# A change to a kernel

A Trainium2 kernel in raw Bass. Each change is traced through the code before it is run; then its result is given, and at the end why.

## The kernel

This version passes the check below. Parts that the changes do not touch are left out, as marked.

~~~python
import numpy as np
from contextlib import ExitStack
import concourse.bass as bass
from concourse import mybir
F32 = mybir.dt.float32
F32R = mybir.dt.float32r
BF16 = mybir.dt.bfloat16
I32 = mybir.dt.int32
U32 = mybir.dt.uint32
ALU = mybir.AluOpType
ACT = mybir.ActivationFunctionType
AX = mybir.AxisListType
P = 128
D = 512
H = 4
C = D // H
KC = D // P
# ... lines 18 to 20 left out
SLOPE = 0.2
EPS = 1e-5
# ... lines 23 to 34 stand in the diff
ZR = 3
GT = 4
# ... lines 37 to 40 left out
def pipeline(n, steps):
    for k in range(-max(a for _, a in steps), n):
        for step, ahead in steps:
            if 0 <= k + ahead < n:
                step(k + ahead)
def need(eng, sem, value):
    if value > 0:
        eng.wait_ge(sem, value)
def chunks(ap):
    return ap.rearrange("p (c n) -> p c n", c=KC)
def heads(ap):
    return ap.rearrange("p (h c) -> p h c", h=H)
def bcast(row):
    return row.rearrange("(a d) -> a d", a=1).to_broadcast([P, row.shape[0]])
def as_row(row):
    return row.rearrange("(a d) -> a d", a=1)
# ... lines 57 to 63 stand in the diff
                pool.sem_clear(q)
def group(nc, c, name, products, **rings):
    s = {p: c.enter_context(nc.semaphore(f"{name}_{p}")) for p in products.split()}
    for p, n in rings.items():
        s[p] = [c.enter_context(nc.semaphore(f"{name}_{p}{u}")) for u in range(n)]
    c.callback(lambda: clear(nc, [q for v in s.values() for q in (v if type(v) is list else [v])]))
    return s
def build(nc, x, xT, xT_rest, src, dst, w, out):
    N, E = x.shape[0], src.shape[0]
    n_tiles = -(-N // P)
# ... lines 74 to 80 stand in the diff
    rows = [nc.dram_tensor(f"rows{l}", [N, 2, D], F32, kind="Internal") for l in range(2)]
    touched = [nc.dram_tensor(f"touched{l}", [P * T, D], F32, kind="Internal") for l in range(2)]
    ordered = nc.dram_tensor("ordered", [P * T + T, 2], I32, kind="Internal")
    trails = [nc.dram_tensor(f"trails{l}", [P, 2 * H], F32, kind="Internal") for l in range(2)]
    nT_table = nc.dram_tensor("nT_table", [-(-n_tiles // GT), P, KC, GT * P], F32, kind="Internal")
    with ctx:
# ... lines 87 to 89 left out
        g["ident"] = sb("ident", [P, P])
# ... lines 91 to 93 left out
        g["whi"], g["wlo"] = sb("whi", [P, KC, D], F32R), sb("wlo", [P, KC, D], F32R)
        g["node_slot"] = sb("node_slot", [P, n_tiles], I32)
        g["gathered"] = [ctx.enter_context(nc.semaphore(f"gathered{u}")) for u in range(R)]
        g["gathered_before"] = [0] * R
        g["w_added"] = [ctx.enter_context(nc.semaphore(f"w_added{u}")) for u in range(WR // 2)]
        for k in ("pads_stored", "dst_all_loaded", "scattered", "window_loaded", "row_fetched", "join_stored"):
            g[k] = ctx.enter_context(nc.semaphore(k))
        g["banks"] = [ctx.enter_context(nc.psum_tensor(f"bank{i}", [P, D], F32)) for i in range(8)]
        with ExitStack() as gnn:
            def sb(name, shape, dt=F32):
                return gnn.enter_context(nc.sbuf_tensor(name, shape, dt))
            g["wr"] = sb("wr", [P, KC, D])
            g["att"] = [sb(f"v_att{l}", [P, D]) for l in range(2)]
            g["shift"] = [sb(f"v_shift{l}", [P, D]) for l in range(2)]
            g["bias_ones"] = sb("bias_ones", [33, P], F32R)
# ... lines 109 to 116 stand in the diff
            transform_first(nc, g)
            edge_pass(nc, 0, g)
            transform_second(nc, g)
            edge_pass(nc, 1, g)
        with ExitStack() as c:
            def sb(name, shape, dt=F32):
                return c.enter_context(nc.sbuf_tensor(name, shape, dt))
# ... lines 124 to 132 left out
def transform_first(nc, g):
    N, E, T, w = g["N"], g["E"], g["T"], g["w"]
    n_tiles, n_full, n_rest = g["n_tiles"], g["n_full"], g["n_rest"]
    e_full, e_rest, e_tiles = g["e_full"], g["e_rest"], g["e_tiles"]
    x, xT, xT_rest, table, ordered = g["x"], g["xT"], g["xT_rest"], g["rows"][0], g["ordered"]
    ident, ident16, earlier, eps = (g[k] for k in ("ident", "ident16", "earlier", "eps"))
    whi, wlo, banks, node_slot = g["whi"], g["wlo"], g["banks"], g["node_slot"]
# ... lines 140 to 155 left out
    with ExitStack() as c:
        def sb(name, shape, dt=F32):
            return c.enter_context(nc.sbuf_tensor(name, shape, dt))
# ... lines 159 to 173 left out
        before = sb("before", [P, P])
# ... lines 175 to 187 left out
        s = group(nc, c, "t0", "wl_loaded w_mean w_centred w_high w_low wr_loaded vectors_loaded att_loaded edges_loaded "
                  "zeroed masks edge_digits paired chain stats aggregated scale inverted offset normed high low "
# ... lines 190 to 196 stand in the diff
            def load(t):
# ... lines 198 to 207 left out
            def store(t):
                r, u = size(t), t % DR
                sp.wait_ge(s["normed"], t + 1)
                sp.wait_ge(s["left"], t + 1)
                sp.dma_start(table[t * P:t * P + r, :, :], row[0:r, u, :, :]).then_inc(s["stored"][u], 16)
# ... lines 213 to 216 left out
        def _(pool):
# ... lines 218 to 298 left out
        def _(dve):
            linked = 0
            def link(ins):
                nonlocal linked
                linked += 1
                ins.then_inc(s["chain"], 1)
                dve.wait_ge(s["chain"], linked)
# ... lines 306 to 318 left out
            dve.tensor_tensor(wlo[:, :, :], wl[:, :, :], whi[:, :, :].bitcast(F32), ALU.subtract).then_inc(s["w_low"], 1)
# ... lines 320 to 376 left out
            def rank(t):
# ... lines 378 to 380 left out
                j, side, step = edge_tile(i), i % 2, i // 2
# ... lines 382 to 390 left out
                dve.tensor_tensor(offset[:, side, (step + 1) % 2, :], offset[:, side, step % 2, :], psJ[side], ALU.add).then_inc(s["running"], 1)
# ... lines 392 to 394 left out
            def derive(t):
# ... lines 396 to 402 stand in the diff
                link(dve.tensor_scalar(g["dst_row"][:, :], dest[:, 1:T + 1], float(N - 1), None, ALU.min))
                dve.tensor_copy(tail[:, :], dest[:, T:T + 1].to_broadcast([P, P])).then_inc(s["tail_spread"], 1)
                dve.tensor_tensor(unlike[:, :], dest[:, 1:T + 1], dest[:, 2:T + 2], ALU.not_equal)
                link(dve.tensor_tensor(same[:, :], dest[:, 1:T + 1], dest[:, 0:T], ALU.is_equal))
# ... lines 407 to 418 stand in the diff
                link(dve.tensor_tensor(inside[:, :], first_end[:, :], count[:, 0:T], ALU.mult))
                link(dve.tensor_reduce(ends_f[:, :], inside[:, :], AX.X, ALU.add))
# ... lines 421 to 428 left out
        def _(pe):
# ... lines 430 to 434 left out
            pe.wait_ge(s["w_low"], 1)
# ... lines 436 to 465 left out
            def look_up(t):
                i = t - RANK
                if 0 <= i < e_tiles:
                    j, side, step = edge_tile(i), i % 2, i // 2
# ... lines 470 to 473 left out
                    pe.matmul(psJ[side], of_lo[0:r, j, :], of_hi[0:r, j, :], start=True, stop=True).then_inc(s["looked_up"], 1)
            def tails_across(t):
                if t == DERIVE:
                    pe.wait_ge(s["tail_spread"], 1)
                    pe.transpose(psO[:, 0:P], tail[:, :], ident[:, :]).then_inc(s["tail_row"], 1)
            pipeline(n_tiles, [(digits_across, 6), (look_up, 4), (multiply, 2), (histogram, 0), (offset_sums, 0), (tails_across, 0)])
def edge_pass(nc, layer, g):
    T, w = g["T"], g["w"]
# ... lines 482 to 523 stand in the diff
                  stored=AR)
        got, got0 = g["gathered"], list(g["gathered_before"])
# ... lines 526 to 548 stand in the diff
        @block.gpsimd
        def _(pool):
# ... lines 551 to 559 stand in the diff
                    return
                b, n = t // 2 * 2 % WR, t % 2 + 1
                pool.wait_ge(s["weighted"], t + 1)
                pool.dma_start(w1[:, b:b + n, :], w2[:, b:b + n, :], accum_op=ALU.add).then_inc(w_added[b // 2], 16)
# ... lines 564 to 573 stand in the diff
            pool.indirect_dma_start(first_row, None, touched[:, :],
# ... lines 575 to 577 left out
            pool.indirect_dma_start(touched[:, :], bass.IndirectOffsetOnAxis(g["join_row"][:, 0:1].bitcast(U32), 0),
                                    joined, None, bounds_check=P * T - 1, oob_is_err=False).then_inc(g["join_stored"], 16)
# ... lines 580 to 617 stand in the diff
            def link(ins):
                nonlocal linked
                linked += 1
# ... lines 621 to 641 stand in the diff
                dve.scalar_tensor_tensor(z[:, b, :, :], z[:, b, :, :], SLOPE, z[:, b, :, :], ALU.mult, ALU.max).then_inc(s["leaky"], 1)
# ... lines 643 to 752 stand in the diff
                                         ALU.mult)
# ... lines 754 to 760 left out
        def _(pe):
            def transposes(t):
                u = t % R
# ... lines 764 to 770 stand in the diff
                pe.wait_ge(s["featT"], t + 1)
# ... lines 772 to 774 left out
                if t == 0:
                    pe.wait_ge(s["ready"], 1)
                pe.matmul(psR[b][:, :], bias_ones[:, :], root_bias[:, :], start=False, stop=True).then_inc(s["root"], 1)
# ... lines 778 to 781 left out
            last.then_inc(s["share_T"], 1)
            pe.wait_ge(s["share_copied"], 1)
            pe.wait_ge(s["summed"], T)
            for h in range(H):
# ... lines 786 to 793 stand in the diff
                            bounds_check=P * g["T"] - 1, oob_is_err=False).then_inc(sem, 16)
def transform_second(nc, g):
    N, w = g["N"], g["w"]
    n_tiles, n_full, n_rest = g["n_tiles"], g["n_full"], g["n_rest"]
    before, table = g["rows"][0], g["rows"][1]
    ident, whi, wlo, banks = g["ident"], g["whi"], g["wlo"], g["banks"]
    psT, psL = banks[0:3], banks[3:6]
    def size(t):
        return P if t < n_full else n_rest
    with ExitStack() as c:
        def sb(name, shape, dt=F32):
            return c.enter_context(nc.sbuf_tensor(name, shape, dt))
# ... lines 806 to 810 left out
        s = group(nc, c, "t1", "vectors_loaded shifted wr_loaded negative exps features transposed high low multiplied left",
                  loaded=VR, stored=VR)
# ... lines 813 to 819 stand in the diff
                r, u = size(t), t % VR
                need(sp, s["features"], t - VR + 1)
                sp.dma_start(vin[0:r, u, :], before[t * P:t * P + r, 1, :]).then_inc(s["loaded"][u], 16)
            def store(t):
                r, u = size(t), t % VR
                sp.wait_ge(s["left"], t + 1)
                sp.dma_start(table[t * P:t * P + r, :, :], row[0:r, u, :, :]).then_inc(s["stored"][u], 16)
# ... lines 827 to 830 left out
        def _(pool):
# ... lines 832 to 837 left out
        def _(act):
            act.dma_start(g["shift"][1][:, :], bcast(w["bl1"])).then_inc(s["vectors_loaded"], 16)
            act.dma_start(add_bias[:, :], bcast(w["bias1"])).then_inc(s["vectors_loaded"], 16)
            act.dma_start(g["wr"][:, :, :], weight_view(w["Wr1"])).then_inc(s["wr_loaded"], 16)
            def exps(t):
                r, b = size(t), t % 4
                act.wait_ge(s["negative"], t + 1)
                act.activation(mn[0:r, b, :], mn[0:r, b, :], ACT.Exp).then_inc(s["exps"], 1)
# ... lines 846 to 896 left out
    for cc in range(KC):
        pe.matmul(ps, hi[:, cc, :], whi[:, cc, :], start=(cc == 0), stop=False)
        pe.matmul(ps, hi[:, cc, :], wlo[:, cc, :], start=False, stop=False)
        last = pe.matmul(ps, lo[:, cc, :], whi[:, cc, :], start=False, stop=(cc == KC - 1))
    return last
def gate(nc, g, inputs):
    N, w, x = g["N"], g["w"], g["x"]
    n_tiles, n_full, n_rest = g["n_tiles"], g["n_full"], g["n_rest"]
    before, out, nT_table = g["rows"][1], g["out"], g["nT_table"]
    ident, whi, wlo, banks, eps = (g[k] for k in ("ident", "whi", "wlo", "banks", "eps"))
    psT, psG, psN = banks[0:3], banks[3:7], banks[7]
# ... lines 908 to 912 left out
    with ExitStack() as c:
        def sb(name, shape, dt=F32):
            return c.enter_context(nc.sbuf_tensor(name, shape, dt))
# ... lines 916 to 919 left out
        nT = sb("g_nT", [P, 2, KC, GT * P])
# ... lines 921 to 927 left out
        s = group(nc, c, "g", "b_loaded x1 stats aggregated scale inverted offset normed transposed high low multiplied units "
                  "summed weights_set norms_loaded norm_merged norms shifted", loaded=GX, stored=OR, stored_T=2)
# ... lines 930 to 936 stand in the diff
                r, u = size(t), t % GX
# ... lines 938 to 940 left out
            def store(t):
                r, u = size(t), t % OR
                sp.wait_ge(s["shifted"], t + 1)
                sp.dma_start(out[t * P:t * P + r, :], shifted[0:r, u, :]).then_inc(s["stored"][u], 16)
            def store_T(t):
                q, last = divmod(t, GT)
                if last == GT - 1 or t == n_tiles - 1:
                    n = width(q)
                    sp.wait_ge(s["high"], t + 1)
                    sp.dma_start(nT_table[q, :, :, 0:n], nT[:, q % 2, :, 0:n]).then_inc(s["stored_T"][q % 2], 16)
# ... lines 951 to 957 left out
        def _(pool):
# ... lines 959 to 1040 left out
            dve.tensor_reduce(unit_sum[:, :], unit_sums[:, :, :], AX.X, ALU.add).then_inc(s["summed"], 1)
# ... lines 1042 to 1070 left out
def merge_inputs(nc, c, w, g):
    w1m, b1m = g["w1m"], g["b1m"]
    def sb(name, shape):
        return c.enter_context(nc.sbuf_tensor(name, shape, F32))
# ... lines 1075 to 1084 left out
    def load(sp):
        for cc in range(KC):
# ... lines 1087 to 1097 left out
        sp.dma_start(gfc2b[:, :], bcast(w["gfc2_b"])).then_inc(loaded, 16)
    return dict(tv1=tv1, w2m=w2m, tv2=tv2, tvb1=tvb1, gfc2T=gfc2T, gfc2b=gfc2b, norm_rows=norm_rows, load=load,
                loaded=loaded, all_loaded=16 * loads)
def merge(nc, g, inputs):
# ... lines 1102 to 1105 left out
    with ExitStack() as c:
        def sb(name, shape):
            return c.enter_context(nc.sbuf_tensor(name, shape, F32))
# ... lines 1109 to 1111 left out
        gv = sb("gv", [P, NE])
        spread_s = c.enter_context(nc.semaphore("mean_spread"))
# ... lines 1114 to 1120 stand in the diff
        @block.tensor
        def _(pe):
# ... lines 1123 to 1129 left out
        def _(dve):
            n = 0
            def link(ins):
                nonlocal n
                n += 1
                ins.then_inc(chain, 1)
                dve.wait_ge(chain, n)
# ... lines 1137 to 1140 left out
            dve.tensor_copy(spread[:, :, :], mean[:, :].unsqueeze(2).to_broadcast([P, KC, P])).then_inc(spread_s, 1)
# ... lines 1142 to 1153 left out
def ffn(nc, out, g):
    N, nT_table = g["N"], g["nT_table"]
    n_tiles, n_full, n_rest = g["n_tiles"], g["n_full"], g["n_rest"]
    lng, ident, eps, banks = g["ln_g"], g["ident"], g["eps"], g["banks"]
    w1m, w2parts, b1m, hidden = g["w1m"], g["w2parts"], g["b1m"], g["hidden"]
    psH, psO = banks[0:2], banks[2:7]
    groups, FO, LEAD = -(-n_tiles // GT), 5, 10
# ... lines 1161 to 1167 left out
    with ExitStack() as c:
        def sb(name, shape):
            return c.enter_context(nc.sbuf_tensor("f_" + name, shape, F32))
        nT = sb("nT", [P, 5, KC, GT * P])
        full = sb("units_full", [2 * F, 2, GT * P])
        y = sb("y", [P, FY, D])
        st6, mv = sb("st6", [P, 2, 6]), sb("mv", [P, MR, 2])
# ... lines 1175 to 1181 stand in the diff
                def step(q):
                    n, u = width(q), q % 5
                    need(sp, s["second"], (q - 4) * GT)
                    sp.dma_start(nT[:, u, :, 0:n], nT_table[q, :, :, 0:n]).then_inc(s["loaded_T"][u], 16)
# ... lines 1186 to 1188 left out
        def _(pool):
# ... lines 1190 to 1197 left out
        def _(dve):
            def low_units(t):
                def step(q):
                    n, b, low = width(q), q % 2, slice(F, 2 * F)
                    dve.wait_ge(s["units"], q + 1)
                    dve.tensor_scalar(full[low, b, 0:n], psH[b][low, 0:n], b1m[low, 0:1], 0.0, ALU.add, ALU.max).then_inc(s["full"], 1)
                    dve.wait_ge(s["full"], q + 1)
                    dve.tensor_tensor(hidden[low, b, 0:n], full[low, b, 0:n], hidden[low, b, 0:n].bitcast(F32),
                                      ALU.subtract).then_inc(s["hidden"], 1)
# ... lines 1207 to 1228 left out
                def step(q):
                    n, b = width(q), q % 2
                    act.wait_ge(s["first"], q + 1)
                    need(act, s["second"], (q - 1) * GT)
                    act.activation(hidden[0:3 * F, b, 0:n], psH[b][0:3 * F, 0:n], ACT.Relu, bias=b1m[:, 0:1]).then_inc(s["units"], 1)
# ... lines 1234 to 1248 left out
                def step(q):
                    n, b, u = width(q), q % 2, q % 5
                    pe.wait_ge(s["loaded_T"][u], 16 * (q // 5 + 1))
                    need(pe, s["hidden"], q - 1)
                    for cc in range(KC):
                        last = pe.matmul(psH[b][0:3 * F, 0:n], w1m[:, cc, :, :].rearrange("p a f -> p (a f)"), nT[:, u, cc, 0:n],
                                         start=(cc == 0), stop=(cc == KC - 1))
                    last.then_inc(s["first"], 1)
# ... lines 1257 to 1270 left out
    flat = {
        "x": a["x"], "src": a["src"], "dst": a["dst"],
        "gfc1T": np.asarray(a["L0_ffn_gfc1_w"]).T, "gfc1_b": np.asarray(a["L0_ffn_gfc1_b"]).reshape(KC, P).T,
        "gfc2T": np.asarray(a["L0_ffn_gfc2_w"]).T, "gfc2_b": a["L0_ffn_gfc2_b"],
        "W1T": np.asarray(a["L0_ffn_W1"]).T, "b1": a["L0_ffn_b1"],
        "W2T": np.asarray(a["L0_ffn_W2"]).T, "b2": a["L0_ffn_b2"],
# ... lines 1277 to 1301 left out
~~~

## The check

Each version is built for the chip and then run in the instruction-level simulator with its race detector on. The run must end, and the outputs must be finite and agree with the reference within bounds. A version can fail by a data race, a semaphore race, a deadlock, NaN or inf, wrong values, a read of memory that it has not written, or a refusal by the build. The simulator fills memory that was never written with NaN and refuses most reads of bytes that still belong to an earlier tile. The race detector takes semaphore waits and drains, with what follows from them, as order. Queue order serves between TensorE's matmuls and transposes, except in the row-tile case below; on another engine it does not order a compute instruction's write after an earlier compute instruction's read, whatever the distance. It also counts as data races, when nothing orders them, two engines on one PSUM bank and 32-partition quadrant, reads included; two matmuls from different row tiles of one tiling mode into one bank and quadrant; and two Pool instructions in which different Q7 cores both read or both write the same 16 partitions, the cores being counted from each operand's start partition. A wait on an engine's compute instruction covers its earlier compute instructions. Most reads of SBUF or PSUM bytes last written under another tensor's name are refused, padding included.

## Change 1, to the kernel above

~~~diff
--- before.py
+++ after.py
@@ -23,12 +23,15 @@
 MERGE = 0.03
 BIG = 1e30
 SKIP = 32768.0
-G = 5
-R = 14
+G = 10
+LAST = (5, 4)
+CATCH = 30
+LEAD = 6
+R = 18
+OWN, SRC = 0, 1
 XR = 8
 TR = 4
 DR = 5
-SR = 4
 MR = 8
 AR = 6
 WR = 6
@@ -57,7 +60,7 @@
 def weight_view(w):
     return w.rearrange("(c p) n -> p c n", p=P)
 def clear(nc, semaphores):
-    with nc.Block() as block:
+    with nc.Block(no_gpsimd_drain=True) as block:
         @block.gpsimd
         def _(pool):
             for q in semaphores:
@@ -74,7 +77,8 @@
     n_full, n_rest = divmod(N, P)
     e_full, e_rest = divmod(E, P)
     e_tiles = e_full + (e_rest > 0)
-    T = -(-(e_tiles) // G) * G
+    T = e_tiles
+    W = T + len(group_sizes(T))
     ctx = ExitStack()
     def sb(name, shape, dt=F32):
         return ctx.enter_context(nc.sbuf_tensor(name, shape, dt))
@@ -109,8 +113,7 @@
             g["src_row"], g["dst_row"] = sb("src_row", [P, T], I32), sb("dst_row", [P, T], I32)
             for k in ("same", "gap", "start_gap", "first_end"):
                 g[k] = sb(k, [P, T])
-            for k in ("same4", "gap4", "gap4_back"):
-                g[k] = sb(k, [P, T // G, H, G])
+            g["same_w"], g["gap_w"] = sb("same_w", [P, H * W]), sb("gap_w", [P, H * W + 1])
             g["joins"] = sb("joins", [P, P])
             g["no_join"] = sb("no_join", [P, 1])
             g["join_row"] = sb("join_row", [P, 1], I32)
@@ -190,7 +193,7 @@
                   "multiplied left one_hots hist hist_copied sums base base_ready slots digit_T digit_copied looked_up counted "
                   "valued running placed tail_spread tail_row",
                   loaded=XR, loaded_T=TR, stored=DR)
-        block = c.enter_context(nc.Block())
+        block = c.enter_context(nc.Block(no_gpsimd_drain=True))
         @block.sync
         def _(sp):
             sp.dma_start(wl[:, :, :], weight_view(w["Wl0"])).then_inc(s["wl_loaded"], 16)
@@ -396,7 +399,10 @@
                 if t != DERIVE:
                     return
                 same, gap, start_gap, first_end = (g[k] for k in ("same", "gap", "start_gap", "first_end"))
-                same4, gap4, gap4_back = (g[k] for k in ("same4", "gap4", "gap4_back"))
+                same_w, gap_w = g["same_w"], g["gap_w"]
+                W = T + len(group_sizes(T))
+                link(dve.memset(same_w[:, :], 0.0))
+                dve.memset(gap_w[:, H * W:], -BIG)
                 dve.wait_ge(g["window_loaded"], 32)
                 dve.tensor_scalar(g["src_row"][:, :], window[:, 1:T + 1, 1], 2, 1, ALU.mult, ALU.add)
                 link(dve.tensor_copy(dest[:, :], window[:, :, 0]))
@@ -407,12 +413,14 @@
                 dve.tensor_scalar(gap[:, :], same[:, :], -1.0, BIG, ALU.add, ALU.mult)
                 dve.tensor_scalar(start_gap[:, :], same[:, :], -BIG, None, ALU.mult)
                 dve.tensor_tensor_scan(inside[:, :], same[:, :], same[:, :], 1.0, ALU.mult, ALU.mult)
-                link(dve.tensor_copy(same4[:, :, :, :], same[:, :].rearrange("p (c g) -> p c g", g=G).unsqueeze(2)
-                                     .to_broadcast([P, T // G, H, G])))
-                link(dve.memset(same4[:, :, :, 0:1], 0.0))
-                link(dve.tensor_scalar(gap4[:, :, :, :], same4[:, :, :, :], -1.0, BIG, ALU.add, ALU.mult))
-                dve.tensor_copy(gap4_back[:, :, :, 0:G - 1], gap4[:, :, :, 1:G])
-                dve.memset(gap4_back[:, :, :, G - 1:G], -BIG)
+                a, at = 0, 0
+                for n in group_sizes(T):
+                    part = heads(same_w[:, a:a + H * (n + 1)])
+                    dve.memset(part[:, :, 1:2], 1.0)
+                    last = dve.tensor_copy(part[:, :, 2:], same[:, at + 1:at + n].unsqueeze(1).to_broadcast([P, H, n - 1]))
+                    a, at = a + H * (n + 1), at + n
+                link(last)
+                link(dve.tensor_scalar(gap_w[:, 0:H * W], same_w[:, :], -1.0, BIG, ALU.add, ALU.mult))
                 link(dve.tensor_tensor(first_end[:, :], inside[:, :], unlike[:, :], ALU.mult))
                 link(dve.tensor_reduce(g["no_join"][:, :], first_end[:, :], AX.X, ALU.add))
                 link(dve.tensor_scalar(g["no_join"][:, :], g["no_join"][:, :], -1.0, 1.0, ALU.mult, ALU.add))
@@ -482,42 +490,65 @@
     table, touched, trails = g["rows"][layer], g["touched"][layer], g["trails"][layer]
     att, wr, bias_ones = g["att"][layer], g["wr"], g["bias_ones"]
     same, gap, start_gap, first_end = (g[k] for k in ("same", "gap", "start_gap", "first_end"))
-    same4, gap4, gap4_back = (g[k] for k in ("same4", "gap4", "gap4_back"))
+    same_w, gap_w = g["same_w"], g["gap_w"]
     ident, banks, whi, wlo = g["ident"], g["banks"], g["whi"], g["wlo"]
     psT, psR, psW, psA = banks[0:2], banks[2:4], banks[4], banks[5]
     halves = table[:, :, :].rearrange("n a d -> (n a) d")
     whole = table[:, :, :].rearrange("n a d -> n (a d)")
     places = touched[:, :].rearrange("(p t) d -> p t d", p=P)
-    N, NC = g["N"], T // G
     following = "Wl1" if layer == 0 else "gfc1T"
+    sizes = group_sizes(T)
+    first = [sum(sizes[:i]) for i in range(len(sizes))]
+    group_of = [i for i, n in enumerate(sizes) for _ in range(n)]
+    NC, W = len(sizes), T + len(sizes)
+    top_size = max(sizes)
+    def span(i):
+        a = H * (first[i] + i)
+        return a, a + H * (sizes[i] + 1)
+    def columns(buf, i):
+        a, b = span(i)
+        return heads(buf[:, a:b])
+    def columns2(buf, i):
+        a, b = span(i)
+        return buf[:, :, a:b].rearrange("p a (h n) -> p a h n", h=H)
+    def back(buf, a, b):
+        return buf[:, a:b][:, ::-1]
+    def share_of(buf, side, t, h):
+        i = group_of[t]
+        q = span(i)[0] + h * (sizes[i] + 1) + 1 + t - first[i]
+        return buf[:, side, q:q + 1]
+    def is_last(t):
+        return t == T - 1 or group_of[t + 1] != group_of[t]
+    weigh_at = []
+    for t in range(T):
+        i = group_of[t]
+        ready = first[i] + sizes[i] + 1
+        weigh_at.append(max(ready, weigh_at[-1] + (0 if t % 2 and t > T - CATCH else 1)) if t else ready)
+    steps = weigh_at[-1] + 5
+    def due(k, at, late):
+        return [t for t in range(T) if at[t] + late == k]
     with ExitStack() as c:
         def sb(name, shape, dt=F32):
             return c.enter_context(nc.sbuf_tensor(f"{name}_e{layer}", shape, dt))
-        vs, nv = sb("vs", [P, R, D]), sb("nv", [P, R, 2, D])
+        ring = sb("ring", [P, R, 3, D])
         nT = sb("nT", [P, 2, KC, P])
         z = sb("z", [P, ZR, 2, D])
         w1, w2 = sb("w1", [P, WR, D]), sb("w2", [P, WR, D])
         acc = sb("acc", [P, AR, D])
-        raw = sb("raw", [P, KC, D])
-        brow = sb("brow", [33, 2, D])
         root_bias = sb("root_bias", [33, D], F32R)
-        lg = sb("lg", [P, 2, 2, H, G])
-        peak = sb("peak", [P, 2, H, G])
-        top = sb("top", [P, NC, H, G])
-        ex = sb("ex", [P, 2, 2 * H * G + H])
-        part, inv = sb("part", [P, 2, H, G]), sb("inv", [P, H, G])
-        carry = sb("carry", [P, H])
-        total = sb("total", [P, NC, H, G])
-        picked = sb("picked", [P, 2, NC, H, G])
-        picked2 = sb("picked2", [P, 2, NC, H])
-        mine = sb("mine", [P, 2, H])
+        lg = sb("lg", [P, 2, H * W])
+        top, total = sb("top", [P, H * W]), sb("total", [P, H * W])
+        peak, inv = (sb(k, [P, H * (top_size + 1)]) for k in ("peak", "inv"))
+        picked2 = sb("picked2", [P, 2, H])
         trail = sb("trail", [P, 2, H])
-        others = sb("others", [P, P, 2, H])
-        share = sb("share", [P, H, P])
-        weigh_s = sb("weigh_s", [P, H, P])
-        share_T = sb("share_T", [P, H, P])
         best, gain, sums, scale4 = (sb(k, [P, H]) for k in ("best", "gain", "sums", "scale4"))
+        raw = w1[:, 0:KC, :]
+        brow = w2[0:33, 0:2, :]
         first_row, joined = w1[:, 0, :], w1[:, 1, :]
+        others = z[:, 0, :, :].rearrange("p a d -> p (a d)").rearrange("p (q b h) -> p q b h", q=P, b=2)
+        share, weigh_s = heads(z[:, 1, 0, :]), heads(z[:, 1, 1, :])
+        share_T = heads(z[:, 2, 0, :])
+        picked = nT[:, :, :, :].rearrange("p b c n -> p (b c n)")[:, 0:2 * H * T].rearrange("p (a h t) -> p a h t", a=2, h=H)
         s = group(nc, c, f"e{layer}", "w_loaded w_high w_low b_loaded chain ready transposed featT root z leaky product product_own logit "
                   "bottom exps shares weighted summed trail_set trail_stored others_loaded "
                   "share_exps share_sums share_in share_T share_copied shared joined cleared",
@@ -526,23 +557,27 @@
         w_added, w0 = g["w_added"], [layer * 16 * len(range(2 * u, T, WR)) for u in range(WR // 2)]
         for t in range(T):
             g["gathered_before"][t % R] += 32
-        block = c.enter_context(nc.Block())
+        block = c.enter_context(nc.Block(no_gpsimd_drain=True))
+        late = [t for t in range(T) if weigh_at[t] + 3 >= T]
         @block.sync
         def _(sp):
             for q in (0, 32):
                 sp.dma_start(brow[q:q + 1, 0, :], as_row(w[f"br{layer}"])).then_inc(s["b_loaded"], 16)
                 sp.dma_start(brow[q:q + 1, 1, :], as_row(w[f"bias{layer}"])).then_inc(s["b_loaded"], 16)
-            sp.dma_start(raw[:, :, :], weight_view(w[following])).then_inc(s["w_loaded"], 16)
+            sp.dma_start(raw, weight_view(w[following])).then_inc(s["w_loaded"], 16)
             def store(t):
                 u = t % AR
                 sp.wait_ge(s["summed"], t + 1)
                 sp.dma_start(places[:, t, :], acc[:, u, :]).then_inc(s["stored"][u], 16)
-            pipeline(T, [(store, 0)])
-            sp.wait_ge(s["trail_set"], 2)
-            sp.dma_start(trails[:, :], trail[:, :, :].rearrange("p a h -> p (a h)")).then_inc(s["trail_stored"], 16)
-            sp.wait_ge(s["trail_stored"], 16)
-            sp.dma_start(others[:, :, :, :].rearrange("p q a h -> p (q a h)"),
-                         bcast(trails[:, :].rearrange("q a -> (q a)"))).then_inc(s["others_loaded"], 16)
+            for t in range(T):
+                if t == late[0]:
+                    sp.wait_ge(s["trail_set"], 2)
+                    sp.dma_start(trails[:, :], trail[:, :, :].rearrange("p a h -> p (a h)")).then_inc(s["trail_stored"], 16)
+                if t == late[1]:
+                    sp.wait_ge(s["trail_stored"], 16)
+                    sp.dma_start(others.rearrange("p q a h -> p (q a h)"),
+                                 bcast(trails[:, :].rearrange("q a -> (q a)"))).then_inc(s["others_loaded"], 16)
+                store(t)
             sp.wait_ge(s["others_loaded"], 16)
             for u in range(AR):
                 sp.wait_ge(s["stored"][u], 16 * len(range(u, T, AR)))
@@ -551,9 +586,9 @@
             def gather(t):
                 u = t % R
                 need(pool, s["weighted"], t - R + 1)
-                pool.indirect_dma_start(nv[:, u, :, :].rearrange("p a d -> p (a d)"), None, whole,
+                pool.indirect_dma_start(ring[:, u, 0:2, :].rearrange("p a d -> p (a d)"), None, whole,
                                         bass.IndirectOffsetOnAxis(g["dst_row"][:, t:t + 1].bitcast(U32), 0)).then_inc(got[u], 16)
-                pool.indirect_dma_start(vs[:, u, :], None, halves,
+                pool.indirect_dma_start(ring[:, u, 2, :], None, halves,
                                         bass.IndirectOffsetOnAxis(g["src_row"][:, t:t + 1].bitcast(U32), 0)).then_inc(got[u], 16)
             def add_own(t):
                 if t % 2 == 0 and t < T - 1:
@@ -564,10 +599,14 @@
             def product_own(t):
                 b = t % ZR
                 pool.wait_ge(s["leaky"], t + 1)
-                pool.tensor_tensor(z[:, b, 1, :], z[:, b, 1, :], att[:, :], ALU.mult).then_inc(s["product_own"], 1)
-            pipeline(T + G + 2, [(lambda t: product_own(t) if t < T else None, 1),
-                                 (lambda t: add_own(t - G - 2) if t > G + 1 else None, 0),
-                                 (lambda t: gather(t) if t < T else None, 7)])
+                pool.tensor_tensor(z[:, b, 0, :], z[:, b, 0, :], att[:, :], ALU.mult).then_inc(s["product_own"], 1)
+            for k in range(-LEAD, steps):
+                if 0 <= k + 1 < T:
+                    product_own(k + 1)
+                for t in due(k, weigh_at, 1):
+                    add_own(t)
+                if 0 <= k + LEAD < T:
+                    gather(k + LEAD)
             pool.wait_ge(s["cleared"], 1)
             for u in range(AR):
                 pool.wait_ge(s["stored"][u], 16 * len(range(u, T, AR)))
@@ -580,38 +619,40 @@
             pool.wait_ge(g["join_stored"], 16 * (layer + 1))
         @block.scalar
         def _(act):
+            act.wait_ge(s["w_loaded"], 16)
+            act.copy(whi[:, :, :], raw).then_inc(s["w_high"], 1)
             def copy_transposed(t):
                 act.wait_ge(s["transposed"], t + 1)
                 need(act, s["root"], t - 1)
                 act.copy(nT[:, t % 2, :, :], chunks(psT[t % 2][:, :])).then_inc(s["featT"], 1)
             def exps(t):
-                i, last = divmod(t, G)
-                if last != G - 1:
+                if not is_last(t):
                     return
+                i = group_of[t]
+                a, b = span(i)
                 act.wait_ge(s["bottom"], i + 1)
-                act.activation(ex[:, i % 2, :], ex[:, i % 2, :], ACT.Exp).then_inc(s["exps"], 1)
+                act.activation(lg[:, :, a:b], lg[:, :, a:b], ACT.Exp).then_inc(s["exps"], 1)
             def weigh(t):
-                i, u, b = t // G, t % R, t % WR
-                probs = ex[:, i % 2, 0:2 * H * G].rearrange("p (a h g) -> p a h g", a=2, h=H)
+                i, u, b = group_of[t], t % R, t % WR
                 act.wait_ge(s["shares"], i + 1)
                 need(act, s["summed"], t - WR + 1)
                 for h in range(H):
-                    act.activation(w1[:, b, h * C:(h + 1) * C], vs[:, u, h * C:(h + 1) * C], ACT.Copy,
-                                   scale=probs[:, 0, h, t % G:t % G + 1])
+                    act.activation(w1[:, b, h * C:(h + 1) * C], ring[:, u, 2, h * C:(h + 1) * C], ACT.Copy, scale=share_of(lg, SRC, t, h))
                 for h in range(H):
-                    last = act.activation(w2[:, b, h * C:(h + 1) * C], nv[:, u, 1, h * C:(h + 1) * C], ACT.Copy,
-                                          scale=probs[:, 1, h, t % G:t % G + 1])
+                    last = act.activation(w2[:, b, h * C:(h + 1) * C], ring[:, u, 1, h * C:(h + 1) * C], ACT.Copy, scale=share_of(lg, OWN, t, h))
                 last.then_inc(s["weighted"], 1)
-            pipeline(T + G + 1, [(lambda t: copy_transposed(t) if t < T else None, 4),
-                                 (lambda t: weigh(t - G - 1) if 0 <= t - G - 1 < T else None, 0),
-                                 (lambda t: exps(t) if t < T else None, 0)])
-            act.wait_ge(s["w_loaded"], 16)
-            act.copy(whi[:, :, :], raw[:, :, :]).then_inc(s["w_high"], 1)
+            for k in range(-4, steps):
+                if 0 <= k + 4 < T:
+                    copy_transposed(k + 4)
+                for t in due(k, weigh_at, 0):
+                    weigh(t)
+                if 0 <= k < T:
+                    exps(k)
             act.wait_ge(s["share_in"], 1)
-            act.activation(share[:, :, :], share[:, :, :], ACT.Exp).then_inc(s["share_exps"], 1)
+            act.activation(share, share, ACT.Exp).then_inc(s["share_exps"], 1)
             act.activation(gain[:, :], gain[:, :], ACT.Exp).then_inc(s["share_exps"], 1)
             act.wait_ge(s["share_T"], 1)
-            act.copy(share_T[:, :, :], heads(psW[:, :])).then_inc(s["share_copied"], 1)
+            act.copy(share_T, heads(psW[:, :])).then_inc(s["share_copied"], 1)
         @block.vector
         def _(dve):
             linked = 0
@@ -621,21 +662,24 @@
                 ins.then_inc(s["chain"], 1)
                 dve.wait_ge(s["chain"], linked)
             link(dve.memset(root_bias[:, :].bitcast(F32), 0.0))
+            dve.memset(lg[:, :, :], -BIG)
             dve.wait_ge(s["b_loaded"], 64)
             for q in (0, 32):
-                dve.tensor_tensor(brow[q:q + 1, 0, :], brow[q:q + 1, 0, :], brow[q:q + 1, 1, :], ALU.subtract)
-            link(dve.memset(carry[:, :], 0.0))
+                last = dve.tensor_tensor(brow[q:q + 1, 0, :], brow[q:q + 1, 0, :], brow[q:q + 1, 1, :], ALU.subtract)
+            link(last)
             for q in (0, 32):
                 link(dve.tensor_copy(root_bias[q:q + 1, :], brow[q:q + 1, 0, :]))
             dve.tensor_tensor(root_bias[32:33, :], brow[32:33, 0, :], root_bias[32:33, :].bitcast(F32),
                               ALU.subtract).then_inc(s["ready"], 1)
+            dve.wait_ge(s["w_high"], 1)
+            dve.tensor_tensor(wlo[:, :, :], raw, whi[:, :, :].bitcast(F32), ALU.subtract).then_inc(s["w_low"], 1)
             def pair_sums(t):
                 u, b = t % R, t % ZR
                 dve.wait_ge(got[u], got0[u] + 32 * (t // R + 1))
                 dve.wait_ge(s["root"], t + 1)
                 need(dve, s["logit"], t - ZR + 1)
-                dve.tensor_tensor(z[:, b, 0, :], psR[t % 2][:, :], vs[:, u, :], ALU.add)
-                dve.tensor_tensor(z[:, b, 1, :], psR[t % 2][:, :], nv[:, u, 1, :], ALU.add).then_inc(s["z"], 1)
+                dve.tensor_tensor(z[:, b, :, :], psR[t % 2][:, :].unsqueeze(1).to_broadcast([P, 2, D]), ring[:, u, 1:3, :],
+                                  ALU.add).then_inc(s["z"], 1)
             def leaky(t):
                 b = t % ZR
                 dve.wait_ge(s["z"], t + 1)
@@ -643,110 +687,107 @@
             def product(t):
                 b = t % ZR
                 dve.wait_ge(s["leaky"], t + 1)
-                dve.tensor_tensor(z[:, b, 0, :], z[:, b, 0, :], att[:, :], ALU.mult).then_inc(s["product"], 1)
+                dve.tensor_tensor(z[:, b, 1, :], z[:, b, 1, :], att[:, :], ALU.mult).then_inc(s["product"], 1)
             def logits(t):
-                b, i = t % ZR, t // G
+                b, i = t % ZR, group_of[t]
                 dve.wait_ge(s["product"], t + 1)
                 dve.wait_ge(s["product_own"], t + 1)
-                dve.tensor_reduce(lg[:, i % 2, :, :, t % G], z[:, b, :, :].rearrange("p a (h c) -> p a h c", h=H), AX.X,
+                dve.tensor_reduce(columns2(lg, i)[:, :, :, t - first[i] + 1], z[:, b, :, :].rearrange("p a (h c) -> p a h c", h=H), AX.X,
                                   ALU.add).then_inc(s["logit"], 1)
             def peaks(t):
-                i, last = divmod(t, G)
-                if last != G - 1:
+                if not is_last(t):
                     return
-                b, at = i % 2, i * G
-                l, m, e = lg[:, b, :, :, :], peak[:, b, :, :], ex[:, b, :]
-                factor = e[:, 2 * H * G:]
+                i = group_of[t]
+                at, n = first[i], sizes[i]
+                a, b = span(i)
+                l, m = columns2(lg, i), peak[:, 0:b - a]
                 dve.wait_ge(s["logit"], t + 1)
-                link(dve.tensor_tensor(l[:, 1, :, :], l[:, 1, :, :], start_gap[:, at:at + G].unsqueeze(1).to_broadcast([P, H, G]),
+                if i:
+                    dve.tensor_scalar(l[:, SRC, :, 0], columns(top, i - 1)[:, :, sizes[i - 1]], gap[:, at:at + 1], None, ALU.add)
+                link(dve.tensor_tensor(l[:, OWN, :, 1:], l[:, OWN, :, 1:], start_gap[:, at:at + n].unsqueeze(1).to_broadcast([P, H, n]),
                                        ALU.add))
-                link(dve.tensor_tensor(m, l[:, 0, :, :], l[:, 1, :, :], ALU.max))
+                link(dve.tensor_tensor(m, lg[:, OWN, a:b], lg[:, SRC, a:b], ALU.max))
+                link(dve.tensor_tensor_scan(m, gap_w[:, a:b], m, -BIG, ALU.add, ALU.max))
+                link(dve.tensor_tensor_scan(back(top, a, b), back(gap_w, a + 1, b + 1), m[:, ::-1], -BIG, ALU.add, ALU.max))
+                dve.tensor_tensor(lg[:, :, a:b], lg[:, :, a:b], top[:, a:b].unsqueeze(1).to_broadcast([P, 2, b - a]),
+                                  ALU.subtract).then_inc(s["bottom"], 1)
+            def sums_up(t):
+                if not is_last(t):
+                    return
+                i = group_of[t]
+                a, b = span(i)
+                q, v = peak[:, 0:b - a], inv[:, 0:b - a]
+                carry = columns2(lg, i)[:, SRC, :, 0]
+                dve.wait_ge(s["exps"], i + 1)
                 if i:
-                    link(dve.scalar_tensor_tensor(m[:, :, 0], top[:, i - 1, :, G - 1], gap[:, at:at + 1], m[:, :, 0],
-                                                  ALU.add, ALU.max))
-                link(dve.tensor_tensor_scan(flat(m), flat(gap4[:, i, :, :]), flat(m), -BIG, ALU.add, ALU.max))
-                link(dve.tensor_tensor_scan(flat(top[:, i, :, :])[:, ::-1], flat(gap4_back[:, i, :, :])[:, ::-1], flat(m)[:, ::-1],
-                                            -BIG, ALU.add, ALU.max))
-                need(dve, s["weighted"], t - 2 * G + 1)
-                dve.tensor_tensor(e[:, 0:2 * H * G].rearrange("p (a n) -> p a n", a=2), l.rearrange("p a h g -> p a (h g)"),
-                                  flat(top[:, i, :, :]).unsqueeze(1).to_broadcast([P, 2, H * G]), ALU.subtract)
-                if i:
-                    dve.scalar_tensor_tensor(factor, top[:, i - 1, :, G - 1], gap[:, at:at + 1], top[:, i, :, 0],
-                                             ALU.add, ALU.subtract).then_inc(s["bottom"], 1)
-                else:
-                    dve.memset(factor, -BIG).then_inc(s["bottom"], 1)
-            def sums_up(t):
-                i, last = divmod(t, G)
-                if last != G - 1:
-                    return
-                b = i % 2
-                e, q = ex[:, b, :], part[:, b, :, :]
-                dve.wait_ge(s["exps"], i + 1)
-                link(dve.tensor_tensor(flat(q), e[:, 0:H * G], e[:, H * G:2 * H * G], ALU.add))
-                if i:
-                    link(dve.tensor_tensor(carry[:, :], total[:, i - 1, :, G - 1], e[:, 2 * H * G:], ALU.mult))
-                    link(dve.tensor_tensor(q[:, :, 0], q[:, :, 0], carry[:, :], ALU.add))
-                link(dve.tensor_tensor_scan(flat(total[:, i, :, :]), flat(same4[:, i, :, :]), flat(q), 0.0, ALU.mult, ALU.add))
-                link(dve.tensor_tensor_scan(flat(inv)[:, ::-1], flat(gap4_back[:, i, :, :])[:, ::-1], flat(total[:, i, :, :])[:, ::-1],
-                                            -BIG, ALU.add, ALU.max))
-                link(dve.reciprocal(inv[:, :, :], inv[:, :, :]))
-                if i:
-                    dve.tensor_tensor(e[:, 2 * H * G:], carry[:, :], inv[:, :, 0], ALU.mult)
-                dve.tensor_tensor(e[:, 0:2 * H * G].rearrange("p (a n) -> p a n", a=2), e[:, 0:2 * H * G].rearrange("p (a n) -> p a n", a=2),
-                                  flat(inv).unsqueeze(1).to_broadcast([P, 2, H * G]), ALU.mult).then_inc(s["shares"], 1)
+                    link(dve.tensor_tensor(carry, carry, columns(total, i - 1)[:, :, sizes[i - 1]], ALU.mult))
+                link(dve.tensor_tensor(q, lg[:, OWN, a:b], lg[:, SRC, a:b], ALU.add))
+                link(dve.tensor_tensor_scan(total[:, a:b], same_w[:, a:b], q, 0.0, ALU.mult, ALU.add))
+                link(dve.tensor_tensor_scan(v[:, ::-1], back(gap_w, a + 1, b + 1), back(total, a, b), -BIG, ALU.add, ALU.max))
+                link(dve.reciprocal(v, v))
+                dve.tensor_tensor(lg[:, :, a:b], lg[:, :, a:b], v.unsqueeze(1).to_broadcast([P, 2, b - a]),
+                                  ALU.mult).then_inc(s["shares"], 1)
             def accumulate(t):
-                i, b = t // G, t % WR
+                b = t % WR
                 dve.wait_ge(w_added[b // 2], w0[b // 2] + 16 * (t // WR + 1))
                 need(dve, s["stored"][t % AR], 16 * (t // AR))
                 if t == 0:
                     dve.tensor_copy(acc[:, 0, :], w1[:, b, :]).then_inc(s["summed"], 1)
-                elif t % G:
+                elif group_of[t] == group_of[t - 1]:
                     dve.wait_ge(s["summed"], t)
                     dve.scalar_tensor_tensor(acc[:, t % AR, :], acc[:, (t - 1) % AR, :], same[:, t:t + 1], w1[:, b, :],
                                              ALU.mult, ALU.add).then_inc(s["summed"], 1)
                 else:
+                    carried = columns2(lg, group_of[t])[:, SRC, :, 0]
                     dve.wait_ge(s["summed"], t)
                     for h in range(H):
                         last = dve.scalar_tensor_tensor(acc[:, t % AR, h * C:(h + 1) * C], acc[:, (t - 1) % AR, h * C:(h + 1) * C],
-                                                        ex[:, i % 2, 2 * H * G + h:2 * H * G + h + 1], w1[:, b, h * C:(h + 1) * C],
-                                                        ALU.mult, ALU.add)
+                                                        carried[:, h:h + 1], w1[:, b, h * C:(h + 1) * C], ALU.mult, ALU.add)
                     last.then_inc(s["summed"], 1)
-            lag = G + 4
-            pipeline(T + lag, [(lambda t: leaky(t) if t < T else None, 2),
-                               (lambda t: logits(t) if t < T else None, 1),
-                               (lambda t: pair_sums(t) if t < T else None, 3),
-                               (lambda t: product(t) if t < T else None, 2),
-                               (lambda t: peaks(t) if t < T else None, 1),
-                               (lambda t: sums_up(t - 1) if 1 <= t <= T else None, 1),
-                               (lambda t: accumulate(t - lag) if t >= lag else None, 0)])
-            dve.wait_ge(s["w_high"], 1)
-            dve.tensor_tensor(wlo[:, :, :], raw[:, :, :], whi[:, :, :].bitcast(F32), ALU.subtract).then_inc(s["w_low"], 1)
-            dve.wait_ge(s["summed"], T)
-            dve.memset(first_row, 0.0).then_inc(s["cleared"], 1)
-            dve.tensor_copy(trail[:, 0, :], top[:, NC - 1, :, G - 1]).then_inc(s["trail_set"], 1)
-            dve.tensor_copy(trail[:, 1, :], total[:, NC - 1, :, G - 1]).then_inc(s["trail_set"], 1)
-            ends = first_end[:, :].rearrange("p (c g) -> p c g", g=G).unsqueeze(2).to_broadcast([P, NC, H, G])
-            dve.tensor_tensor(picked[:, 0, :, :, :], top[:, :, :, :], ends, ALU.mult)
-            link(dve.tensor_tensor(picked[:, 1, :, :, :], total[:, :, :, :], ends, ALU.mult))
-            link(dve.tensor_reduce(picked2[:, :, :, :], picked[:, :, :, :, :], AX.X, ALU.add))
-            link(dve.tensor_reduce(mine[:, :, :], picked2[:, :, :, :].rearrange("p a c h -> p a h c"), AX.X, ALU.add))
+            for k in range(-3, T):
+                for step, ahead in ((leaky, 2), (logits, 1), (pair_sums, 3), (product, 2), (peaks, 1)):
+                    if 0 <= k + ahead < T:
+                        step(k + ahead)
+                for t in due(k, weigh_at, 3):
+                    accumulate(t)
+                if k >= 0:
+                    sums_up(k)
+                if k == T - 1:
+                    dve.wait_ge(s["shares"], NC)
+                    dve.tensor_copy(trail[:, 0, :], columns(top, NC - 1)[:, :, sizes[-1]]).then_inc(s["trail_set"], 1)
+                    dve.tensor_copy(trail[:, 1, :], columns(total, NC - 1)[:, :, sizes[-1]]).then_inc(s["trail_set"], 1)
+            for i, n in enumerate(sizes):
+                dve.tensor_copy(picked[:, 0, :, first[i]:first[i] + n], columns(top, i)[:, :, 1:])
+                last = dve.tensor_copy(picked[:, 1, :, first[i]:first[i] + n], columns(total, i)[:, :, 1:])
+            link(last)
+            link(dve.tensor_tensor(picked.rearrange("p a h t -> p (a h) t"), picked.rearrange("p a h t -> p (a h) t"),
+                                   first_end[:, :].unsqueeze(1).to_broadcast([P, 2 * H, T]), ALU.mult))
+            link(dve.tensor_reduce(picked2[:, :, :], picked, AX.X, ALU.add))
+            mine = picked2
+            for k in range(T, steps - 2):
+                for t in due(k, weigh_at, 3):
+                    accumulate(t)
             dve.wait_ge(s["others_loaded"], 16)
-            link(dve.tensor_tensor(share[:, :, :], others[:, :, 0, :].rearrange("p q h -> p h q"),
+            link(dve.tensor_tensor(share, others[:, :, 0, :].rearrange("p q h -> p h q"),
                                    g["joins"][:, :].unsqueeze(1).to_broadcast([P, H, P]), ALU.add))
-            link(dve.tensor_reduce(best[:, :], share[:, :, :], AX.X, ALU.max))
+            link(dve.tensor_reduce(best[:, :], share, AX.X, ALU.max))
             link(dve.tensor_tensor(best[:, :], best[:, :], mine[:, 0, :], ALU.max))
             link(dve.tensor_tensor(gain[:, :], mine[:, 0, :], best[:, :], ALU.subtract))
-            dve.tensor_tensor(share[:, :, :], share[:, :, :], best[:, :].unsqueeze(2).to_broadcast([P, H, P]),
-                              ALU.subtract).then_inc(s["share_in"], 1)
+            dve.tensor_tensor(share, share, best[:, :].unsqueeze(2).to_broadcast([P, H, P]), ALU.subtract).then_inc(s["share_in"], 1)
             dve.wait_ge(s["share_exps"], 2)
-            link(dve.tensor_tensor(weigh_s[:, :, :], share[:, :, :], others[:, :, 1, :].rearrange("p q h -> p h q"), ALU.mult))
+            link(dve.tensor_tensor(weigh_s, share, others[:, :, 1, :].rearrange("p q h -> p h q"), ALU.mult))
             dve.sem_inc(s["share_sums"], 1)
-            link(dve.tensor_reduce(sums[:, :], weigh_s[:, :, :], AX.X, ALU.add))
+            link(dve.tensor_reduce(sums[:, :], weigh_s, AX.X, ALU.add))
             link(dve.tensor_tensor(gain[:, :], gain[:, :], mine[:, 1, :], ALU.mult))
             link(dve.tensor_tensor(sums[:, :], sums[:, :], gain[:, :], ALU.add))
             link(dve.tensor_scalar(sums[:, :], sums[:, :], g["no_join"][:, 0:1], None, ALU.add))
             link(dve.reciprocal(scale4[:, :], sums[:, :]))
             link(dve.tensor_tensor(gain[:, :], gain[:, :], scale4[:, :], ALU.mult))
+            for k in range(steps - 2, steps):
+                for t in due(k, weigh_at, 3):
+                    accumulate(t)
+            dve.wait_ge(s["summed"], T)
+            dve.memset(first_row, 0.0).then_inc(s["cleared"], 1)
             dve.wait_ge(g["row_fetched"], 16 * (layer + 1))
             for h in range(H):
                 last = dve.tensor_scalar(first_row[:, h * C:(h + 1) * C], first_row[:, h * C:(h + 1) * C], gain[:, h:h + 1], None,
@@ -764,7 +805,7 @@
                 pe.wait_ge(got[u], got0[u] + 32 * (t // R + 1))
                 need(pe, s["featT"], t - 1)
                 for cc in range(KC):
-                    last = pe.transpose(psT[t % 2][:, cc * P:(cc + 1) * P], nv[:, u, 0, cc * P:(cc + 1) * P], ident[:, :])
+                    last = pe.transpose(psT[t % 2][:, cc * P:(cc + 1) * P], ring[:, u, 0, cc * P:(cc + 1) * P], ident[:, :])
                 last.then_inc(s["transposed"], 1)
             def roots(t):
                 b = t % 2
@@ -786,8 +827,11 @@
                 last = pe.matmul(psA[:, h * C:(h + 1) * C], share_T[:, h, :], acc[:, (T - 1) % AR, h * C:(h + 1) * C],
                                  start=True, stop=True)
             last.then_inc(s["shared"], 1)
-def flat(ap):
-    return ap.rearrange("p h g -> p (h g)")
+def group_sizes(T):
+    sizes = []
+    while sum(sizes) < T - sum(LAST):
+        sizes.append(min(G, T - sum(LAST) - sum(sizes)))
+    return sizes + list(LAST)
 def fetch_over(pool, g, layer, to, t, r, sem):
     pool.indirect_dma_start(to, None, g["touched"][layer][:, :],
                             bass.IndirectOffsetOnAxis(g["node_slot"][0:r, t:t + 1].bitcast(U32), 0),
@@ -813,7 +857,7 @@
         replaced, replaced0 = g["gathered"], list(g["gathered_before"])
         for t in range(n_tiles):
             g["gathered_before"][t % VR] += 16
-        block = c.enter_context(nc.Block())
+        block = c.enter_context(nc.Block(no_gpsimd_drain=True))
         @block.sync
         def _(sp):
             def load(t):
@@ -930,7 +974,7 @@
         replaced, replaced0 = g["gathered"], list(g["gathered_before"])
         for t in range(n_tiles):
             g["gathered_before"][t % GX] += 16
-        block = c.enter_context(nc.Block())
+        block = c.enter_context(nc.Block(no_gpsimd_drain=True))
         @block.sync
         def _(sp):
             def load(t):
@@ -1114,7 +1158,7 @@
         gated = c.enter_context(nc.semaphore("gate_product"))
         chain = c.enter_context(nc.semaphore("merge_chain"))
         c.callback(lambda: clear(nc, [spread_s, gated, chain]))
-        block = c.enter_context(nc.Block())
+        block = c.enter_context(nc.Block(no_gpsimd_drain=True))
         @block.sync
         def _(sp):
             sp.wait_ge(loaded, all_loaded)
@@ -1175,7 +1219,7 @@
         s = group(nc, c, "f", "first units full hidden second stats aggregated scale inverted offset centred scaled",
                   loaded_T=5)
         added, added0 = g["gathered"], list(g["gathered_before"])
-        block = c.enter_context(nc.Block())
+        block = c.enter_context(nc.Block(no_gpsimd_drain=True))
         @block.sync
         def _(sp):
             def load_T(t):
~~~

### Trace

1. Hunks in order.
- Constants: G=10, LAST=(5,4), CATCH=30, LEAD=6, R=18, OWN/SRC added; SR removed.
- Blocks: `no_gpsimd_drain=True` on each printed block.
- build: T=e_tiles, W; same_w and gap_w replace same4, gap4, gap4_back.
- derive: fills same_w and gap_w.
- edge_pass: group helpers and weigh_at; `ring` replaces vs/nv. raw and brow are views of w1 and w2; others, share, weigh_s and share_T are views of z; picked is a view of nT.
- SP: trail traffic moves between stores. Pool, ACT and DVE loops use due().
- whi/wlo are made first. The softmax scans use a carry column. Tail accumulates interleave with the join.
- PE reads ring. group_sizes replaces flat.

2. Layout. Each head of a group gets n+1 columns. same_w is 0 in column 0, 1 in column 1, then same[at+1..at+n-1]. gap_w is (same_w-1)*BIG: -BIG, 0, then 0 or -BIG. In derive the zero memset is linked before the part writes; `link(last)` covers them before gap_w reads. gap_w[H*W] is set separately to -BIG. Is the shifted read `back(gap_w, a+1, b+1)` in bounds? For the last group b=H*W, so it ends at H*W+1, the allocated size.

3. Forward maxima. Column 0 of m is max(-BIG, SRC0). SRC0 is previous top + gap[at], or the initial -BIG for group 0. The scan adds -BIG entering column 0, so a previous head is cut off; column 1 adds 0 and takes the carry. Backward, column 0 adds gap_w[1]=0 and gets column 1's segment top. SRC0-top is therefore the old factor's exponent. OWN0 gives exp(-1e30)=0. No NaN arises.

4. Sums. carry = exp * previous total, linked. total[0]=q0=carry (same_w 0); total[1]=1*carry+q1. v[0]=max(v[1], total[0])=v[1], positive in group 0 too. The final multiply leaves carry*inv in SRC0, the old factor. accumulate reads it through w_added, behind weighted, behind `act.wait_ge(s["shares"], i + 1)`: ordered.

5. Single buffers peak and inv. m is read by the backward scan, which is linked, before sums_up writes q. q's last reader, the total scan, is linked before the next m. inv is read by the unlinked shares multiply, but the next group's links precede the next write of v and cover it. The unlinked SRC0 tensor_scalar is covered by the following OWN link.

6. z halves. pair_sums adds psR to ring[1:3]: half 0 own, half 1 source. Pool multiplies half 0, DVE half 1, and logits writes lg in the same order as OWN=0, SRC=1. The operand pair is one PSUM and one SBUF tensor, legal for VectorE. ring[0:2] holds the whole dst row, ring[2] the src half; PE transposes ring[0]. Sizes match.

7. raw in w1, brow in w2. The ACT copy waits w_loaded, DVE waits w_high and then reads raw for wlo. The first weigh writes w1/w2 only after shares 1, a later DVE instruction, so both raw reads and the brow reads are covered. Readers and writers use w1/w2's own name. Earlier matmul readers of whi are in the previous block.

8. z reused. The others DMA overwrites z[:,0] after trail_set 2, which DVE raises at k=T-1 after `dve.wait_ge(s["shares"], NC)`; all logits, each having waited product_own, are earlier. Does DVE writing share over its own old reads have a wait? others_loaded follows trail_set, so yes. ACT's share_T lies further down the chain. Sizes: 128*2*4=1024=2*512.

9. picked in nT: 8T of 1024 floats, needing T≤128; T's value is not printed. The old readers are PE roots. pair_sums(T-1) waited `s["root"], t + 1`, so DVE's write is after the last nT read and ACT's writes.

10. Schedule, trial T=64: sizes 10*5,5,5,4. weigh_at: t=0→11, 34→45, 35→45, 40→51, 49→55, 50→56, 54→58, 55→61, 59→63, 60→65, 63→66; steps=71. gather(18) at k=12 needs weigh(0) at 11. In general gather(t) at t-6 needs weigh(t-18), at most t-7.

11. Could the catch-up lock? weigh(47) at ACT 54 needs summed 42, accumulate(41) at DVE 54. ACT's exps(54) follows weigh, and DVE's sums_up(54) waits for it; accumulate stands before sums_up in that step, so it resolves. accumulate(41) needs Pool's add at k=52, ahead of that. accumulate(54) at DVE 61 needs the pair's weigh(55) at ACT 61: shares from sums_up(59), summed 50 from k=58. Pool 62 needs leaky(63), issued earlier in DVE 61. No cycle.

12. Tail. accumulates: 55 at 64, 56/57 at 65, 58/59 at 66, 60/61 at 68, 62/63 at 69=steps-2, after the join. ACT needs summed 58 for weigh(63), done at 65, so it reaches share_in. SP: late[0]=55; trail_set comes at k=63, and accumulates before that need only stores up to 48. store(55) is needed by accumulate(61), later. The ranges meet: -3..T-1, T..steps-3, steps-2..steps-1. `cleared` still follows summed T.

13. A group of size 1 (T a multiple of 10) would make an empty `part[:, :, 2:]` copy. T is not printed, so nothing establishes it. The same holds for the pad-storing lines with the new T.

14. Removed Pool drain. edge_pass's Pool ends on join_stored; product_own is waited on by DVE; gathers are waited on by readers, adds by accumulate. sem_clear executes on the sequencer. Other Pool bodies are mostly left out.

15. Space. ring adds 108-84=24 KiB. Removed: raw 8, brow 4, others 4, share trio 6 KiB, picked about 2 KiB; lg and the masks shift by about 1 to 2 KiB. Growth is small. Four more gathered semaphores are needed; the total cannot be formed. Uses of N, SR or flat in omitted lines are not visible, while printed uses are gone.

16. Weighing. No printed line yields a fault. The riskiest access is the DMA of others into z[:,0], closed by trail_set after the shares wait; next is the catch-up, closed by accumulate before sums_up. What remains is hidden: T, pads, undrained Pool work. A pass is forecast.

Verdict before the run: it passes the check (chance of passing: 77 in 100).

### Result

The version passed the check. It also gave the right result on a Trainium2 chip.

## Why change 1 passed

A near version deadlocked:

~~~text
DeadlockException: Deadlock detected!
simulate(): machine quiescent with 27 timeline(s) still parked — deadlock:
  core 0 I-10844: parked on SemWait { wait: SyncWait { sync_type: semaphore, id: 202, ant_name: Some("e0_summed"), wait_mode: sem_ge_imm, wait_value: Some(61), wait_reg: None }, receive_overhead_ns: 8 }
  core 0 I-12260: parked on SemWait { wait: SyncWait { sync_type: semaphore, id: 199, ant_name: Some("e0_exps"), wait_mode: sem_ge_imm, wait_value: Some(8), wait_reg: None }, receive_overhead_ns: 7 }
[cut]
~~~

From that version to this one:

~~~diff
--- before.py
+++ after.py
@@ -559,5 +559,5 @@
             g["gathered_before"][t % R] += 32
         block = c.enter_context(nc.Block(no_gpsimd_drain=True))
-        late = [t for t in range(T) if weigh_at[t] + 3 > T]
+        late = [t for t in range(T) if weigh_at[t] + 3 >= T]
         @block.sync
         def _(sp):
@@ -746,13 +746,15 @@
                     last.then_inc(s["summed"], 1)
             for k in range(-3, T):
-                for step, ahead in ((leaky, 2), (logits, 1), (pair_sums, 3), (product, 2), (peaks, 1), (sums_up, 0)):
+                for step, ahead in ((leaky, 2), (logits, 1), (pair_sums, 3), (product, 2), (peaks, 1)):
                     if 0 <= k + ahead < T:
                         step(k + ahead)
+                for t in due(k, weigh_at, 3):
+                    accumulate(t)
+                if k >= 0:
+                    sums_up(k)
                 if k == T - 1:
                     dve.wait_ge(s["shares"], NC)
                     dve.tensor_copy(trail[:, 0, :], columns(top, NC - 1)[:, :, sizes[-1]]).then_inc(s["trail_set"], 1)
                     dve.tensor_copy(trail[:, 1, :], columns(total, NC - 1)[:, :, sizes[-1]]).then_inc(s["trail_set"], 1)
-                for t in due(k, weigh_at, 3):
-                    accumulate(t)
             for i, n in enumerate(sizes):
                 dve.tensor_copy(picked[:, 0, :, first[i]:first[i] + n], columns(top, i)[:, :, 1:])
~~~

The tightest place is the cycle between ACT and DVE in the late steps. In one step ACT runs `weigh(t)` and then `exps(k)`. `weigh` waits on `summed` for t-5, and `sums_up(k)` on DVE waits on `exps`. DVE must therefore issue the accumulate due at k before `sums_up(k)`, and the printed order does so: `accumulate(t)`, then `sums_up(k)`.

The near version had `(sums_up, 0)` in the step list, ahead of the accumulates. Its message fits exactly. The printed lines name no engine. `e0_summed` at 61 is the value that ACT's `weigh(66)` waits for, and SP's `store(60)` too; both need `accumulate(60)`. `e0_exps` at 8 is DVE's `sums_up` for group 7, whose `exps` stands behind that weigh.

T is not printed. T=79 fits: `weigh_at[66]` = 74, `weigh_at[60]` + 3 = 74, and group 7 ends at 74. Other T fit too, 78 for one. With the accumulate first, its inputs are ready: for T=79 the pair 60/61 is weighed at 71 and added by Pool at 72.

The rule comes from the code: each engine issues its stream in order, so a wait holds back everything behind it. The change of `late` from `>` to `>=` only moves the trail traffic earlier among the stores. Alone it is not run, and it does not touch this cycle.

The trace in hindsight. Step 11 decided it. With T=64 it found the same cycle, `weigh(47)` against `exps(54)`, and closed it with "accumulate stands before sums_up in that step". Recounted, `weigh_at[47]` = 54, `summed` 42, and `accumulate(41)` at 54 all hold. The T=64 schedule in steps 10 and 12 and the sizes in step 15 also hold. 

Steps 9 and 13 left T open, step 14 the Pool bodies without the drain, and step 15 the space and semaphore totals; these rested on left-out lines. The pass settles them for this input: T fits `picked`, no build refusal came, and the chip run was right. T=64 was a trial value. It is not the real one if the near version had the same sizes, since with T=64 the near order would already lock at `summed` 41 and `exps` 6.

To carry over. When a softwired schedule lets one engine catch up in later steps, list for a late step the in-order work of both engines, and check that each engine issues what the other's first wait needs before its own wait on the other.
